# A change to a kernel

A Trainium2 kernel in raw Bass. Each change is traced through the code before it is run; then its result is given, and at the end why.

## The inputs

The reference program's inputs, by name, type and shape:

~~~text
L0_attn_hidden_states: float32 [2, 2048, 1024]
L0_attn_w_qkv: float32 [1536, 1024]
L0_attn_b_qkv: float32 [1536]
L0_attn_w_dense: float32 [1024, 1024]
L0_attn_b_dense: float32 [1024]
L0_ffn_W: float32 [1024, 1024]
L0_ffn_b: float32 [1024]
L0_ffn_A: float32 [1024, 32]
L0_ffn_Bmat: float32 [32, 1024]
L0_ffn_LiMEs: float32 [8, 32]
~~~

## The kernel

This version passes the check below. Parts that the changes do not touch are left out, as marked.

~~~python
from contextlib import ExitStack
import concourse.bass as bass
from concourse import mybir
ALU = mybir.AluOpType
ACT = mybir.ActivationFunctionType
F32 = mybir.dt.float32
F16 = mybir.dt.float16
BF16 = mybir.dt.bfloat16
AX = mybir.AxisListType
RMAX = bass.bass_isa.ReduceOp.max
P = 128
B, S, D = 2, 2048, 1024
KC = D // P
N_KV, QH, HD = 8, 4, 32
HALF = HD // 2
GROUPS = B * N_KV
TG = 512
STEPS = B * S // TG
E, RANK = 8, 32
NQK = N_KV * (QH + 1) * HD
# ... lines 21 to 27 stand in the diff
SM_SCALE = 1.0 / HD
ALPHA_OVER_RANK = 16.0 / RANK
WS = 256.0
CS = 256.0
SHIFT = 2048.0
NEG = -1.0e30
LOWEST = -3.0e38
LN_EPS = 1e-5
SCALE_EPS = 1e-6
ONES_ROW = 256.0
# ... lines 38 to 43 stand in the diff
def is_vertical(block):
    return (block + 1) % VERT == 0
def max_banks(t):
    banks = []
# ... lines 48 to 51 left out
    full, rest = n // PSUM_BANK, n % PSUM_BANK
# ... lines 53 to 63 left out
        pieces = [(BLK * oldest, BLK)]
        pieces += [(BLK * j, BLK) for j in range(oldest) if is_vertical(j)]
        banks.append(dict(t=t, heads=list(range(QH)), pieces=pieces, seg=full,
                          mask=None if is_vertical(oldest) else "late queries"))
# ... lines 68 to 149 left out
    begin, at = {}, 0
# ... lines 151 to 197 left out
        now = [o for o in options if o[0] <= pe]
# ... lines 199 to 270 left out
def mk_recurrent_d1(nc, x, w1, b_qk, b_v, w_out, b_out, b_ffn, adapter_out, limes, limes_t, rope, consts, out):
    q_parts = nc.dram_tensor("q_parts", [2, N_KV + 1, P, B * S], F16).ap()
    k_parts = nc.dram_tensor("k_parts", [2, N_KV + 1, HD, B * S], F16).ap()
    v_parts = nc.dram_tensor("v_parts", [N_KV + 1, B, P, NT * HD], F32).ap()
    xt_parts = nc.dram_tensor("xt_parts", [2, STEPS, P, KC * TG], F16).ap()
    ctx_parts = nc.dram_tensor("ctx_parts", [2, GROUPS, NCH, P, TG], F16).ap()
    with ExitStack() as whole:
        def keep(name, shape, dt):
            return whole.enter_context(nc.sbuf_tensor(name, shape, dt))
        ident32 = keep("ident32", [P, P], F32)
        ident16 = keep("ident16", [P, P], F16)
        ident_bf = keep("ident_bf", [P, P], BF16)
        pair_odd = keep("pair_odd", [P, P], F32)
        mask_q = keep("mask_q", [P, P], BF16)
        mask_k = keep("mask_k", [P, P], BF16)
        mask_early = keep("mask_early", [P, BLK], BF16)
        mask_late = keep("mask_late", [P, BLK], BF16)
        zstack = keep("zstack", [P, B * S], F16)
# ... lines 289 to 310 stand in the diff
        def sem(name):
            return ctx.enter_context(nc.semaphore(name))
# ... lines 313 to 319 stand in the diff
        eps = sb("eps", [P, 1], F32)
        xin = [sb(f"xin{i}", [P, TT, D], F32) for i in range(2)]
        stats = sb("stats", [P, TT, 12], F32)
        moments = sb("moments", [P, TT, 2], F32)
        deviation = sb("deviation", [P, TT], F32)
        rstd = sb("rstd", [P, TT], F32)
        xt_hi = [sb(f"xt_hi{i}", [P, KC, TG], F16) for i in range(2)]
        xt_lo = [sb(f"xt_lo{i}", [P, KC, TG], F16) for i in range(2)]
        raw = [sb(f"raw{i}", [P, TG], F32) for i in range(2)]
        by_cos = [sb(f"by_cos{i}", [P, TG], F32) for i in range(2)]
        by_sin = [sb(f"by_sin{i}", [P, TG], F32) for i in range(2)]
        rotated = [sb(f"rotated{i}", [P, TG], F32) for i in range(2)]
        r_hi = [sb(f"r_hi{i}", [P, TG], F16) for i in range(2)]
        r_lo = [sb(f"r_lo{i}", [P, TG], F16) for i in range(2)]
# ... lines 334 to 339 stand in the diff
        w_loaded = [sem(f"w_loaded{i}") for i in range(STAGES)]
        w_hi_done = sem("w_hi_done")
        w_lo_done = sem("w_lo_done")
        zeroed = sem("zeroed")
        pad_stored = sem("pad_stored")
        x_loaded = [sem(f"x_loaded{i}") for i in range(2)]
        stats_done = sem("stats_done")
# ... lines 347 to 351 left out
        xt_hi_done = sem("xt_hi_done")
        xt_lo_done = sem("xt_lo_done")
        xt_stored = [sem(f"xt_stored{i}") for i in range(2)]
# ... lines 355 to 360 stand in the diff
        r_hi_done = sem("r_hi_done")
        r_lo_done = sem("r_lo_done")
# ... lines 363 to 374 stand in the diff
            return 2 * r + s
        def tokens(r, s):
            return bass.ds(r * TG + s * S, TG)
# ... lines 378 to 386 left out
        def _(sp):
            sp.dma_start(cpack[:, :], consts).then_inc(c_loaded, 16)
            w_v = w1.rearrange("(k p) n -> p k n", p=P)
            for n, (c, w) in enumerate(pieces):
                if n >= STAGES:
# ... lines 392 to 411 stand in the diff
                            if f < N_KV:
                                sp.dma_start(q_parts[part, f, :, tokens(r, s)], half[f % 2][:, :]).then_inc(r_stored[f % 2], 16)
                                continue
                            for a in range(2):
# ... lines 416 to 434 stand in the diff
                    for f in range(NF):
                        k = step_of(r, s) * NF + f
                        pool.wait_ge(parts_done, RING0 + k + 1)
                        pool.wait_ge(r_lo_done, k + 1)
                        nc.gpsimd.tensor_tensor(rotated[f % 2][:, :], by_cos[f % 2][:, :], by_sin[f % 2][:, :],
                                                ALU.add).then_inc(rotated_done, 1)
        @block.scalar
        def _(act):
            x_v = x.rearrange("(i t p) d -> i t p d", t=TT, p=P)
            def load_x(r, s):
                for t in range(TT):
                    act.dma_start(xin[s][:, t, :], x_v[s * NCH + r, t]).then_inc(x_loaded[s], 16)
            def split_weights(n):
                c, w = pieces[n]
                act.wait_ge(w_loaded[n % STAGES], 16 * (n // STAGES + 1))
                nc.scalar.activation(w1_hi[:, :, c:c + w], wstage[n % STAGES][:, :, 0:w], ACT.Copy,
                                     scale=WS).then_inc(w_hi_done, 1)
            def deviate(r, s):
                act.wait_ge(moments_done, (step_of(r, s) + 1) * TT)
                nc.scalar.activation(deviation[:, :], moments[:, :, 1], ACT.Sqrt,
                                     bias=eps[:, 0:1]).then_inc(deviation_done, 1)
            def split_xt(r, s, k):
                if k == 0:
                    act.wait_ge(projected, (step_of(r, s) + 1) * (NF + TT))
                    act.wait_ge(xt_stored[s], STORED0 + 32 * r)
# ... lines 460 to 465 stand in the diff
            for n in range(EARLY):
                split_weights(n)
            deviate(0, 0)
            load_x(0, 1)
            for k in range(KC):
                split_xt(0, 0, k)
                if EARLY + k < len(pieces):
# ... lines 473 to 480 stand in the diff
                    before = sum(16 * stores_of(i) for i in range(f % 2, f, 2))
                    act.wait_ge(r_stored[f % 2], STORED0 + step_of(r, s) * STEP_STORES[f % 2] + before)
                    nc.scalar.activation(r_hi[f % 2][:, :], rotated[f % 2][:, :], ACT.Copy).then_inc(r_hi_done, 1)
                for s in range(B):
                    more = not (last and s == 1)
# ... lines 486 to 503 stand in the diff
            def split_weights(n):
                c, w = pieces[n]
# ... lines 506 to 518 stand in the diff
                    nc.vector.bn_aggr(moments[:, t, :], stats[:, t, :]).then_inc(moments_done, 1)
                dve.wait_ge(deviation_done, n)
                nc.vector.reciprocal(rstd[:, :], deviation[:, :]).then_inc(rstd_done, 1)
                dve.wait_ge(rstd_done, n)
                for t in range(TT):
                    nc.vector.tensor_scalar(xin[s][:, t, :], xin[s][:, t, :], moments[:, t, 0:1], rstd[:, t:t + 1],
                                            ALU.subtract, ALU.mult).then_inc(xn_done, 1)
            def split_xt(r, s, k):
                dve.wait_ge(xt_hi_done, step_of(r, s) * KC + k + 1)
                nc.vector.tensor_tensor(xt_lo[s][:, k, :], TURN[k % 2][:, :], xt_hi[s][:, k, :],
# ... lines 529 to 537 stand in the diff
            for dst, at, w in ((ident32, 0, P), (ident16, 0, P), (ident_bf, 0, P), (pair_odd, P, P),
# ... lines 539 to 544 stand in the diff
            for k in range(KC):
                split_xt(0, 0, k)
                if EARLY + k < len(pieces):
# ... lines 548 to 555 stand in the diff
                    nc.vector.tensor_tensor(r_lo[f % 2][:, :], rotated[f % 2][:, :], r_hi[f % 2][:, :],
# ... lines 557 to 594 stand in the diff
            def turn(r, s, k):
                n = step_of(r, s)
                if k == 0:
                    pe.wait_ge(xn_done, (n + 1) * TT)
                pe.wait_ge(xt_lo_done, n * KC + k + 1)
                for t in range(TT):
                    last = nc.tensor.transpose(TURN[k % 2][:, t * P:(t + 1) * P],
                                               xin[s][:, t, k * P:(k + 1) * P], ident32[:, :])
                last.then_inc(turned, 1)
            pe.sem_inc(projected, PROJ0)
# ... lines 605 to 651 stand in the diff
        u = sb("u", [P, NTOK * E], F32)
        logits = sb("logits", [P, NTOK, E], F32)
        work = sb("work", [P, NTOK, E], F32)
        probs = sb("probs", [P, NTOK, E], F32)
        equal = sb("equal", [P, NTOK, E], F32)
        m1 = sb("m1", [P, NTOK], F32)
        m2 = sb("m2", [P, NTOK], F32)
# ... lines 659 to 758 stand in the diff
            step(nc.vector.tensor_scalar(u[:, :], banks[1][:, 0:NTOK * E], half_inv[:, 0:1], None, ALU.mult))
            step(nc.vector.scalar_tensor_tensor(logits[:, :, :].rearrange("p t e -> p (t e)"),
                                                banks[1][:, NTOK * E:2 * NTOK * E], half_inv[:, 1:2], u[:, :],
# ... lines 762 to 768 stand in the diff
            step(nc.vector.tensor_reduce(m1[:, :], probs[:, :, :], AX.X, ALU.max))
            step(nc.vector.tensor_tensor(equal[:, :, :], probs[:, :, :], wide(m1), ALU.is_equal))
            step(nc.vector.tensor_reduce(ties[:, :], equal[:, :, :], AX.X, ALU.add))
            step(nc.vector.scalar_tensor_tensor(work[:, :, :].rearrange("p t e -> p (t e)"),
                                                equal[:, :, :].rearrange("p t e -> p (t e)"), -2.0,
                                                probs[:, :, :].rearrange("p t e -> p (t e)"), ALU.mult, ALU.add))
            step(nc.vector.tensor_reduce(m2[:, :], work[:, :, :], AX.X, ALU.max))
            step(nc.vector.tensor_scalar(ties[:, :], ties[:, :], 2.0, None, ALU.is_ge))
# ... lines 777 to 800 stand in the diff
    UNITS = len([1 for o in order if o[0] == "values"])
    BANKS = len([1 for o in order if o[0] in ("bank", "row")])
    LEAD_BANKS = len([1 for k, _ in lead if k in ("bank", "row")])
# ... lines 804 to 809 left out
    with ExitStack() as ctx:
        def sb(name, shape, dt):
            return ctx.enter_context(nc.sbuf_tensor(name, shape, dt))
        def sem(name):
            return ctx.enter_context(nc.semaphore(name))
# ... lines 815 to 830 left out
        MAXB, SCOREB, CTXB, SUMB = banks[0:3], banks[3:6], banks[6], banks[7]
# ... lines 832 to 1225 left out
def finish(nc, x, xt_parts, ctx_parts, w_hi, w_lo, zstack, bstack, b_out, out, banks):
    TT, NH = TG // P, D // PSUM_BANK
    PAIRS = TT * NH
    with ExitStack() as ctx:
        def sb(name, shape, dt):
            return ctx.enter_context(nc.sbuf_tensor(name, shape, dt))
        def sem(name):
            return ctx.enter_context(nc.semaphore(name))
# ... lines 1234 to 1236 left out
        bias = sb("bias", [P, D], F32)
# ... lines 1238 to 1241 left out
        GATEB, DENSEB = banks[0:4], banks[4:8]
# ... lines 1243 to 1308 left out
        def _(dve):
# ... lines 1310 to 1312 left out
            with dve.Fori(0, STEPS // 2) as r:
                for n in range(2 * PAIRS):
# ... lines 1315 to 1322 left out
                    nc.vector.tensor_tensor(gated[n % 2][:, :], dense[n % 2][:, :], gate[n % 2][:, :],
                                            ALU.mult).then_inc(gated_done, 1)
        @block.tensor
        def _(pe):
            pe.sem_inc(dense_full, FULL0)
            with pe.Fori(0, STEPS // 2) as r:
                def gates(n):
# ... lines 1330 to 1338 left out
                    nc.tensor.matmul(GATEB[n % 4][:, :], zstack[0:ZROWS, bass.ds(r * TG + s * S + t * P, P)],
                                     bstack[0:ZROWS, cols], start=False, stop=True).then_inc(gate_full, 1)
                def outputs(n):
# ... lines 1342 to 1350 left out
                    last.then_inc(dense_full, 1)
# ... lines 1352 to 1356 left out
def kernel(L0_attn_hidden_states, L0_attn_w_qkv, L0_attn_b_qkv, L0_attn_w_dense, L0_attn_b_dense,
# ... lines 1358 to 1362 left out
    bias = np.asarray(L0_attn_b_qkv).reshape(N_KV, QH + 2, 2, HALF)
    w_q = w[:, :QH].transpose(0, 2, 1, 3, 4).reshape(N_KV * QH * HD, D)
    b_q = bias[:, :QH].transpose(0, 2, 1, 3).reshape(-1)
    w_k = w[:, QH].reshape(2, N_KV // 2, 2, HALF, D).transpose(0, 2, 1, 3, 4).reshape(N_KV * HD, D)
    b_k = bias[:, QH].reshape(2, N_KV // 2, 2, HALF).transpose(0, 2, 1, 3).reshape(-1)
# ... lines 1368 to 1374 stand in the diff
    angle = np.arange(S, dtype=f32)[None, :] * inv_freq[:, None]
    cos, sin = np.cos(angle.astype(np.float64)), np.sin(angle.astype(np.float64))
    rope = np.stack([np.tile(cos, (2 * QH, 1)), np.concatenate([np.tile(sin, (QH, 1)), np.tile(-sin, (QH, 1))])], axis=1)
    i = np.arange(P)
    later = np.where(i[None, :] > i[:, None], NEG, 0.0)
    consts = np.concatenate([np.eye(P), i[:, None] == 2 * (i[None, :] // 2) + 1, later, later.T,
# ... lines 1381 to 1403 left out
~~~

## The check

Each version is built for the chip and then run in the instruction-level simulator with its race detector on. The run must end, and the outputs must be finite and agree with the reference within bounds. A version can fail by a data race, a semaphore race, a deadlock, NaN or inf, wrong values, a read of memory that it has not written, or a refusal by the build. The simulator fills memory that was never written with NaN and refuses most reads of bytes that still belong to an earlier tile.

## Change 1, to the kernel above

~~~diff
--- before.py
+++ after.py
@@ -21,7 +21,8 @@
 NF = NQK // P
 NV = N_KV * HD
 NAT = E + RANK
-W1N = NQK + NV + NAT
+NVA = NV + NAT
+W1N = NVA + NQK
 BLK, LOCAL, VERT = 64, 16, 8
 NT = S // P
 NCH = S // TG
@@ -38,6 +39,7 @@
 PSUM_BANK = 512
 STACK = 3 * HD
 ZROWS = 3 * RANK + 3
+STAGES = 4
 MAXRING, SCORERING, PROBRING, ADDRING = 3, 3, 6, 2
 GROUP = 3
 HOP, PLACING, LEAD, RESERVE = 200.0, 3500.0, 5000, 3000
@@ -289,22 +291,25 @@
         bstack = keep("bstack", [P, D], F16)
         banks = [whole.enter_context(nc.psum_tensor(f"bank{i}", [P, PSUM_BANK], F32)) for i in range(8)]
         with ExitStack() as stage:
-            natural = stage.enter_context(nc.sbuf_tensor("natural", [P, B * NT, NAT], F32))
-            project(nc, x, w1, b_qk, b_v, rope, consts, q_parts, k_parts, xt_parts, ident32, ident16,
-                    ident_bf, pair_odd, mask_q, mask_k, mask_early, mask_late, v_parts, natural, banks)
-            route(nc, limes, limes_t, adapter_out, b_ffn, natural, ident32, pair_odd, zstack, bstack, banks)
+            stages = stage.enter_context(nc.sbuf_tensor("stages", [P, STAGES, KC * P], F32))
+            both = stage.enter_context(nc.sbuf_tensor("both", [P, 2, B * NT * E], F32))
+            project(nc, x, w1, b_qk, b_v, rope, consts, limes_t, adapter_out, b_ffn, q_parts, k_parts, xt_parts,
+                    v_parts, ident32, ident16, ident_bf, pair_odd, mask_q, mask_k, mask_early, mask_late,
+                    stages, both, zstack, bstack, banks)
+            route(nc, limes, stages, both, ident32, pair_odd, zstack, banks)
         with ExitStack() as stage:
             w_hi = stage.enter_context(nc.sbuf_tensor("w_hi", [P, 2 * KC, D], F16))
             w_lo = stage.enter_context(nc.sbuf_tensor("w_lo", [P, 2 * KC, D], F16))
             attend(nc, q_parts, k_parts, v_parts, ctx_parts, w_out, w_hi, w_lo, ident16, ident_bf,
                    mask_q, mask_k, mask_early, mask_late, banks)
             finish(nc, x, xt_parts, ctx_parts, w_hi, w_lo, zstack, bstack, b_out, out, banks)
-def project(nc, x, w1, b_qk, b_v, rope, consts, q_parts, k_parts, xt_parts, ident32, ident16,
-            ident_bf, pair_odd, mask_q, mask_k, mask_early, mask_late, v_parts, natural, banks):
+def project(nc, x, w1, b_qk, b_v, rope, consts, limes_t, adapter_out, b_ffn, q_parts, k_parts, xt_parts,
+            v_parts, ident32, ident16, ident_bf, pair_odd, mask_q, mask_k, mask_early, mask_late,
+            stages, both, zstack, bstack, banks):
     WP = P
-    pieces = [(c, min(WP, W1N - c)) for c in range(0, W1N, WP)]
+    pieces = [(c, min(WP, NVA - c)) for c in range(0, NVA, WP)] + [(c, WP) for c in range(NVA, W1N, WP)]
+    NVP = len(pieces) - NF
     TT = TG // P
-    STAGES = 3
     with ExitStack() as ctx:
         def sb(name, shape, dt):
             return ctx.enter_context(nc.sbuf_tensor(name, shape, dt))
@@ -313,7 +318,13 @@
         cpack = sb("cpack", [P, 4 * P + 2 * BLK], F32)
         w1_hi = sb("w1_hi", [P, KC, W1N], F16)
         w1_lo = sb("w1_lo", [P, KC, W1N], F16)
-        wstage = [sb(f"wstage{i}", [P, KC, WP], F32) for i in range(STAGES)]
+        wstage = [stages[:, i, :].rearrange("p (k n) -> p k n", n=WP) for i in range(STAGES)]
+        z_t = stages[0:RANK, :, :].rearrange("p a n -> p (a n)")
+        natural_z = [sb(f"natural_z{i}", [P, TT, RANK], F32) for i in range(2)]
+        z_step = [sb(f"z_step{i}", [RANK, TG], F32) for i in range(2)]
+        lim_t = sb("lim_t", [RANK, E], F32)
+        rest, amat, brow = stages[0:1, 0:2, :], stages[0:RANK, 2, :], stages[0:1, 3, :]
+        bparts = sb("bparts", [1, 3, D], F16)
         bqk = sb("bqk", [P, NF], F32)
         bv = sb("bv", [P, NV + NAT], F32)
         table = sb("table", [P, 2, S], F32)
@@ -334,6 +345,7 @@
         vst = [sb(f"vst{i}", [P, N_KV, TT * HD], F32) for i in range(2)]
         zero16, zero32 = xt_hi[1], vst[1]
         TURN, PROJ = banks[0:2], banks[2:6]
+        ZB, DELTAB = banks[6], banks[7]
         c_loaded = sem("c_loaded")
         small_loaded = sem("small_loaded")
         c_ready = sem("c_ready")
@@ -355,6 +367,13 @@
         projected = sem("projected")
         raw_done = sem("raw_done")
         v_done = sem("v_done")
+        z_turned = sem("z_turned")
+        z_copied = sem("z_copied")
+        delta_full = sem("delta_full")
+        delta_out = sem("delta_out")
+        adapter_loaded = sem("adapter_loaded")
+        b_steps = sem("b_steps")
+        b_placed = sem("b_placed")
         v_stored = [sem(f"v_stored{i}") for i in range(2)]
         parts_done = sem("parts_done")
         rotated_done = sem("rotated_done")
@@ -363,12 +382,14 @@
         r_stored = [sem(f"r_stored{i}") for i in range(2)]
         LO0 = 2
         PROJ0 = 2 * (NF + TT)
-        V0 = TT
+        RAW0 = 4
         RING0 = 2
         STORED0 = 64
         PADS = 5 * 16
+        B_STEPS = 6
         EARLY = 3
-        TURN_AT = 4
+        TURN_AT = 6
+        Z_AT, DELTA_AT = 8, 11
         def following(r, s):
             return (r, 1) if s == 0 else (r + 1, 0)
         def step_of(r, s):
@@ -392,20 +413,30 @@
                     sp.wait_ge(w_lo_done, n - STAGES + 1)
                 sp.dma_start(wstage[n % STAGES][:, :, 0:w], w_v[:, :, c:c + w]).then_inc(w_loaded[n % STAGES], 16)
                 if n == STAGES:
+                    sp.dma_start(lim_t[:, :], limes_t).then_inc(small_loaded, 16)
                     sp.dma_start(bqk[:, :], b_qk).then_inc(small_loaded, 16)
                     sp.dma_start(bv[:, :], b_v.partition_broadcast(P)).then_inc(small_loaded, 16)
                     sp.dma_start(table[:, :, :], rope).then_inc(small_loaded, 16)
-            sp.wait_ge(zeroed, 1)
+            sp.wait_ge(zeroed, 2)
             for part in range(2):
                 sp.dma_start(q_parts[part, N_KV, :, 0:S], zero16[:, 0:NCH, :].rearrange("p a b -> p (a b)")).then_inc(pad_stored, 16)
                 sp.dma_start(k_parts[part, N_KV, :, 0:S], zero16[0:HD, 0:NCH, :].rearrange("p a b -> p (a b)")).then_inc(pad_stored, 16)
             sp.dma_start(v_parts[N_KV, 0], zero32[:, 0:N_KV // 2, :].rearrange("p a b -> p (a b)")).then_inc(pad_stored, 16)
+            sp.wait_ge(w_lo_done, len(pieces))
+            sp.dma_start(amat, adapter_out).then_inc(adapter_loaded, 16)
+            sp.dma_start(brow, b_ffn).then_inc(adapter_loaded, 16)
+            sp.wait_ge(b_steps, B_STEPS)
+            for i in range(3):
+                sp.dma_start(bstack[3 * RANK + i:3 * RANK + i + 1, :], bparts[0:1, i, :]).then_inc(b_placed, 16)
             def body(r, _):
                 for s in range(B):
                     sp.wait_ge(xt_lo_done, LO0 + (step_of(r, s) + 1) * KC)
                     for part, xt in enumerate((xt_hi, xt_lo)):
                         sp.dma_start(xt_parts[part, s * NCH + r],
                                      xt[s][:, :, :].rearrange("p k t -> p (k t)")).then_inc(xt_stored[s], 16)
+                    sp.wait_ge(v_done, (step_of(r, s) + 1) * TT)
+                    sp.dma_start(v_parts[0:N_KV, s, :, bass.ds(r * TT * HD, TT * HD)].rearrange("g p x -> p g x"),
+                                 vst[s][:, :, :]).then_inc(v_stored[s], 16)
                     for f in range(NF):
                         sp.wait_ge(r_lo_done, RING0 + step_of(r, s) * NF + f + 1)
                         for part, half in enumerate((r_hi, r_lo)):
@@ -416,19 +447,21 @@
                                 sp.dma_start(k_parts[part, (f - N_KV) * QH:(f - N_KV + 1) * QH,
                                                      a * HALF:(a + 1) * HALF, tokens(r, s)],
                                              half[f % 2][a * QH * HALF:(a + 1) * QH * HALF, :]).then_inc(r_stored[f % 2], 16)
-                    sp.wait_ge(v_done, V0 + (step_of(r, s) + 1) * TT)
-                    sp.dma_start(v_parts[0:N_KV, s, :, bass.ds(r * TT * HD, TT * HD)].rearrange("g p x -> p g x"),
-                                 vst[s][:, :, :]).then_inc(v_stored[s], 16)
             for_all_steps(sp, body)
             sp.wait_ge(pad_stored, PADS)
+            sp.wait_ge(b_placed, 48)
             for s in range(2):
                 sp.wait_ge(v_stored[s], 16 + 16 * NCH)
                 sp.wait_ge(xt_stored[s], STORED0 + 32 * NCH)
                 sp.wait_ge(r_stored[s], STORED0 + STEP_STORES[s] * STEPS)
         @block.gpsimd
         def _(pool):
-            nc.gpsimd.memset(zero16[:, :, :], 0.0)
+            nc.gpsimd.memset(zero16[:, :, :], 0.0).then_inc(zeroed, 1)
+            pool.wait_ge(zeroed, 1)
             nc.gpsimd.memset(zero32[:, :, :], 0.0).then_inc(zeroed, 1)
+            pool.wait_ge(zeroed, 2)
+            nc.gpsimd.memset(zstack[3 * RANK:ZROWS, :], ONES_ROW).then_inc(zeroed, 1)
+            pool.wait_ge(zeroed, 3)
             pool.sem_inc(rotated_done, RING0)
             with pool.Fori(0, NCH) as r:
                 for s in range(B):
@@ -460,6 +493,8 @@
                 act.wait_ge(turned, step_of(r, s) * KC + k + 1)
                 nc.scalar.activation(xt_hi[s][:, k, :], TURN[k % 2][:, :], ACT.Copy).then_inc(xt_hi_done, 1)
             load_x(0, 0)
+            act.sem_inc(raw_done, RAW0)
+            act.sem_inc(z_copied, 1)
             for i in range(2):
                 act.sem_inc(r_stored[i], STORED0)
                 act.sem_inc(xt_stored[i], STORED0)
@@ -473,8 +508,9 @@
                     split_weights(EARLY + k)
             for n in range(EARLY + KC, len(pieces)):
                 split_weights(n)
-            act.wait_ge(small_loaded, 48)
+            act.wait_ge(small_loaded, 64)
             act.wait_ge(pad_stored, PADS)
+            act.wait_ge(w_lo_done, len(pieces))
             def body(r, last):
                 def split_rotated(s, f):
                     act.wait_ge(rotated_done, RING0 + step_of(r, s) * NF + f + 1)
@@ -486,18 +522,24 @@
                     if not last:
                         act.wait_ge(turned, (step_of(r, s) + 1) * KC)
                         load_x(r + 1, s)
-                    if more:
-                        deviate(*following(r, s))
-                    for i in range(NF + TT):
+                    for i in range(TT + NF):
+                        f = i - TT
+                        if f == 0 and more:
+                            deviate(*following(r, s))
                         if more and TURN_AT <= i < TURN_AT + KC:
                             split_xt(*following(r, s), i - TURN_AT)
-                        if i < NF:
+                        if i == Z_AT + 1:
+                            act.wait_ge(z_turned, step_of(r, s) + 1)
+                            nc.scalar.activation(z_step[s][:, :], ZB[0:RANK, :], ACT.Copy)
+                            nc.scalar.activation(z_t[:, tokens(r, s)], ZB[0:RANK, :], ACT.Copy).then_inc(z_copied, 1)
+                        if f >= 0:
                             act.wait_ge(projected, PROJ0 + step_of(r, s) * (NF + TT) + i + 1)
-                            act.wait_ge(parts_done, step_of(r, s) * NF + i + 1)
-                            nc.scalar.activation(raw[i % 2][:, :], PROJ[(s * (NF + TT) + i) % 4][:, :], ACT.Identity,
-                                                 bias=bqk[:, i:i + 1], scale=1.0 / WS).then_inc(raw_done, 1)
-                        if 0 < i <= NF:
-                            split_rotated(s, i - 1)
+                            act.wait_ge(parts_done, step_of(r, s) * NF + f + 1)
+                            nc.scalar.activation(raw[f % 2][:, :], PROJ[(s * (NF + TT) + i) % 4][:, :], ACT.Identity,
+                                                 bias=bqk[:, f:f + 1], scale=1.0 / WS).then_inc(raw_done, 1)
+                        if f > 0:
+                            split_rotated(s, f - 1)
+                    split_rotated(s, NF - 1)
             for_all_steps(act, body)
         @block.vector
         def _(dve):
@@ -506,13 +548,14 @@
                 dve.wait_ge(w_hi_done, n + 1)
                 nc.vector.scalar_tensor_tensor(w1_lo[:, :, c:c + w], wstage[n % STAGES][:, :, 0:w], WS,
                                                w1_hi[:, :, c:c + w], ALU.mult, ALU.subtract).then_inc(w_lo_done, 1)
+            def take_stats(r, s, t):
+                if t == 0:
+                    dve.wait_ge(x_loaded[s], 16 * TT * r + 16 * TT)
+                for i in range(2):
+                    nc.vector.bn_stats(stats[:, t, 6 * i:6 * i + 6],
+                                       xin[s][:, t, i * 512:(i + 1) * 512]).then_inc(stats_done, 1)
             def normalise(r, s):
                 n = step_of(r, s) + 1
-                dve.wait_ge(x_loaded[s], 16 * TT * r + 16 * TT)
-                for t in range(TT):
-                    for i in range(2):
-                        nc.vector.bn_stats(stats[:, t, 6 * i:6 * i + 6],
-                                           xin[s][:, t, i * 512:(i + 1) * 512]).then_inc(stats_done, 1)
                 dve.wait_ge(stats_done, n * 2 * TT)
                 nc.vector.memset(rstd[:, :], 0.0)
                 for t in range(TT):
@@ -529,9 +572,9 @@
                                         ALU.subtract).then_inc(xt_lo_done, 1)
             nc.vector.memset(eps[:, :], LN_EPS)
             dve.sem_inc(xt_lo_done, LO0)
-            dve.sem_inc(v_done, V0)
             dve.sem_inc(parts_done, RING0)
             dve.sem_inc(r_lo_done, RING0)
+            dve.sem_inc(delta_out, 1)
             dve.sem_inc(v_stored[0], 16)
             dve.sem_inc(v_stored[1], 16)
             dve.wait_ge(c_loaded, 16)
@@ -539,6 +582,8 @@
                                (mask_q, 2 * P, P), (mask_k, 3 * P, P), (mask_early, 4 * P, BLK),
                                (mask_late, 4 * P + BLK, BLK)):
                 nc.vector.tensor_copy(dst[:, :], cpack[:, at:at + w]).then_inc(c_ready, 1)
+            for t in range(TT):
+                take_stats(0, 0, t)
             normalise(0, 0)
             for n in range(EARLY):
                 split_weights(n)
@@ -548,8 +593,23 @@
                     split_weights(EARLY + k)
             for n in range(EARLY + KC, len(pieces)):
                 split_weights(n)
-            dve.wait_ge(small_loaded, 48)
+            dve.wait_ge(small_loaded, 64)
             dve.wait_ge(pad_stored, PADS)
+            dve.wait_ge(adapter_loaded, 32)
+            steps = [0]
+            def step(ins):
+                steps[0] += 1
+                ins.then_inc(b_steps, 1)
+                dve.wait_ge(b_steps, steps[0])
+            step(nc.vector.tensor_copy(bparts[:, 0, :], brow))
+            step(nc.vector.tensor_tensor(rest[:, 0, :], brow, bparts[:, 0, :], ALU.subtract))
+            step(nc.vector.tensor_copy(bparts[:, 1, :], rest[:, 0, :]))
+            step(nc.vector.tensor_tensor(rest[:, 1, :], rest[:, 0, :], bparts[:, 1, :], ALU.subtract))
+            step(nc.vector.tensor_copy(bparts[:, 2, :], rest[:, 1, :]))
+            step(nc.vector.tensor_scalar(bstack[0:RANK, :], amat, WS, None, ALU.mult))
+            nc.vector.tensor_scalar(bstack[RANK:2 * RANK, :], amat, WS, None, ALU.mult)
+            nc.vector.scalar_tensor_tensor(bstack[2 * RANK:3 * RANK, :], amat, WS, bstack[0:RANK, :],
+                                           ALU.mult, ALU.subtract)
             def body(r, last):
                 def split_rotated(s, f):
                     dve.wait_ge(r_hi_done, step_of(r, s) * NF + f + 1)
@@ -557,38 +617,45 @@
                                             ALU.subtract).then_inc(r_lo_done, 1)
                 for s in range(B):
                     more = not (last and s == 1)
-                    if more:
-                        normalise(*following(r, s))
                     now = bass.ds(r * TG, TG)
-                    for n in range(NF + TT):
+                    tile = (s * NCH + r) * TT
+                    for n in range(TT + NF):
+                        f = n - TT
+                        if f < 0:
+                            dve.wait_ge(projected, PROJ0 + step_of(r, s) * (NF + TT) + n + 1)
+                            bank = PROJ[(s * (NF + TT) + n) % 4]
+                            if n == 0:
+                                dve.wait_ge(v_stored[s], 16 * r + 16)
+                            nc.vector.scalar_tensor_tensor(
+                                vst[s][:, :, n * HD:(n + 1) * HD],
+                                bank[:, 0:NV].rearrange("p (g d) -> p g d", d=HD), 1.0 / WS,
+                                bv[:, 0:NV].rearrange("p (g d) -> p g d", d=HD), ALU.mult, ALU.add)
+                            nc.vector.scalar_tensor_tensor(both[:, 0, bass.ds((tile + n) * E, E)], bank[:, NV:NV + E],
+                                                           1.0 / WS, bv[:, NV:NV + E], ALU.mult, ALU.add)
+                            nc.vector.tensor_scalar(natural_z[s][:, n, :], bank[:, NV + E:NVA], 1.0 / WS, None,
+                                                    ALU.mult).then_inc(v_done, 1)
+                            if more:
+                                take_stats(*following(r, s), n)
+                            continue
+                        if f == 0 and more:
+                            normalise(*following(r, s))
                         if more and TURN_AT <= n < TURN_AT + KC:
                             split_xt(*following(r, s), n - TURN_AT)
-                        if n < NF:
-                            k = step_of(r, s) * NF + n
-                            dve.wait_ge(raw_done, k + 1)
-                            dve.wait_ge(rotated_done, k + 1)
-                            i = n % 2
-                            nc.vector.tensor_tensor(by_cos[i][:, :], raw[i][:, :], table[:, 0, now], ALU.mult)
-                            nc.vector.tensor_tensor(by_sin[i][64:P, :], raw[i][0:64, :], table[0:64, 1, now], ALU.mult)
-                            nc.vector.tensor_tensor(by_sin[i][0:64, :], raw[i][64:P, :], table[64:P, 1, now],
-                                                    ALU.mult).then_inc(parts_done, 1)
-                            if n:
-                                split_rotated(s, n - 1)
-                            continue
-                        t = n - NF
-                        dve.wait_ge(projected, PROJ0 + step_of(r, s) * (NF + TT) + n + 1)
-                        bank = PROJ[(s * (NF + TT) + n) % 4]
-                        if t == 0:
-                            dve.wait_ge(v_stored[s], 16 * r + 16)
-                        nc.vector.scalar_tensor_tensor(
-                            vst[s][:, :, t * HD:(t + 1) * HD],
-                            bank[:, 0:NV].rearrange("p (g d) -> p g d", d=HD), 1.0 / WS,
-                            bv[:, 0:NV].rearrange("p (g d) -> p g d", d=HD), ALU.mult, ALU.add)
-                        nc.vector.scalar_tensor_tensor(natural[:, (s * NCH + r) * TT + t, :], bank[:, NV:NV + NAT],
-                                                       1.0 / WS, bv[:, NV:NV + NAT], ALU.mult,
-                                                       ALU.add).then_inc(v_done, 1)
-                        if t == 0:
-                            split_rotated(s, NF - 1)
+                        if n == DELTA_AT + 1:
+                            dve.wait_ge(delta_full, step_of(r, s) + 1)
+                            nc.vector.tensor_scalar(both[:, 1, bass.ds(tile * E, TT * E)], DELTAB[:, 0:TT * E], 1.0,
+                                                    None, ALU.mult).then_inc(delta_out, 1)
+                        k = step_of(r, s) * NF + f
+                        dve.wait_ge(raw_done, RAW0 + k + 1)
+                        dve.wait_ge(rotated_done, k + 1)
+                        i = f % 2
+                        nc.vector.tensor_tensor(by_cos[i][:, :], raw[i][:, :], table[:, 0, now], ALU.mult)
+                        nc.vector.tensor_tensor(by_sin[i][64:P, :], raw[i][0:64, :], table[0:64, 1, now], ALU.mult)
+                        nc.vector.tensor_tensor(by_sin[i][0:64, :], raw[i][64:P, :], table[64:P, 1, now],
+                                                ALU.mult).then_inc(parts_done, 1)
+                        if f:
+                            split_rotated(s, f - 1)
+                    split_rotated(s, NF - 1)
             for_all_steps(dve, body)
         @block.tensor
         def _(pe):
@@ -605,47 +672,61 @@
             pe.wait_ge(c_ready, 8)
             for k in range(KC):
                 turn(0, 0, k)
+            pe.wait_ge(small_loaded, 64)
             def body(r, last):
                 for s in range(B):
                     n = step_of(r, s)
                     pe.wait_ge(xt_lo_done, LO0 + (n + 1) * KC)
-                    for i in range(NF + TT):
+                    for i in range(TT + NF):
+                        f = i - TT
                         if not (last and s == 1) and TURN_AT <= i < TURN_AT + KC:
                             turn(*following(r, s), i - TURN_AT)
-                        if s == 0 and not last and i <= NF:
-                            pe.wait_ge(w_lo_done, i + 1 if i < NF else len(pieces))
-                        if i < 4:
-                            pe.wait_ge(v_done, n * TT + i + 1)
+                        if i == Z_AT:
+                            pe.wait_ge(v_done, (n + 1) * TT)
+                            pe.wait_ge(z_copied, n + 1)
+                            for t in range(TT):
+                                mm = nc.tensor.matmul(ZB[0:RANK, t * P:(t + 1) * P], natural_z[s][:, t, :],
+                                                      ident32[:, :], start=(t == 0), stop=(t == TT - 1))
+                            mm.then_inc(z_turned, 1)
+                        if i == DELTA_AT:
+                            pe.wait_ge(z_copied, n + 2)
+                            pe.wait_ge(delta_out, n + 1)
+                            for t in range(TT):
+                                mm = nc.tensor.matmul(DELTAB[:, t * E:(t + 1) * E], z_step[s][:, t * P:(t + 1) * P],
+                                                      lim_t[:, :], start=(t == 0), stop=(t == TT - 1))
+                            mm.then_inc(delta_full, 1)
+                        if s == 0 and not last:
+                            pe.wait_ge(w_lo_done, NVP if f < 0 else NVP + f + 1)
+                        if TT <= i < 2 * TT:
+                            pe.wait_ge(v_done, n * TT + i - TT + 1)
                         else:
-                            pe.wait_ge(raw_done, n * NF + i - 3)
+                            pe.wait_ge(raw_done, n * NF + i + 1 if i < TT else RAW0 + n * NF + i - 2 * TT + 1)
                         dst = PROJ[(s * (NF + TT) + i) % 4]
                         for k in range(KC):
-                            if i < NF:
-                                cols = slice(i * P, (i + 1) * P)
+                            if f >= 0:
+                                cols = slice(NVA + f * P, NVA + (f + 1) * P)
                                 pairs = ((w1_hi[:, k, cols], xt_hi[s][:, k, :]), (w1_hi[:, k, cols], xt_lo[s][:, k, :]),
                                          (w1_lo[:, k, cols], xt_hi[s][:, k, :]))
                                 width = TG
                             else:
-                                toks = slice((i - NF) * P, (i - NF + 1) * P)
-                                pairs = ((xt_hi[s][:, k, toks], w1_hi[:, k, NQK:W1N]), (xt_hi[s][:, k, toks], w1_lo[:, k, NQK:W1N]),
-                                         (xt_lo[s][:, k, toks], w1_hi[:, k, NQK:W1N]))
-                                width = NV + NAT
+                                toks = slice(i * P, (i + 1) * P)
+                                pairs = ((xt_hi[s][:, k, toks], w1_hi[:, k, 0:NVA]), (xt_hi[s][:, k, toks], w1_lo[:, k, 0:NVA]),
+                                         (xt_lo[s][:, k, toks], w1_hi[:, k, 0:NVA]))
+                                width = NVA
                             for m, (stay, move) in enumerate(pairs):
                                 mm = nc.tensor.matmul(dst[:, 0:width], stay, move, start=(k == 0 and m == 0),
                                                       stop=(k == KC - 1 and m == 2))
                         mm.then_inc(projected, 1)
             for_all_steps(pe, body)
-def route(nc, limes, limes_t, adapter_out, b_ffn, natural, ident32, pair_odd, zstack, bstack, banks):
+def route(nc, limes, stages, both, ident32, pair_odd, zstack, banks):
     NTOK = B * NT
     with ExitStack() as ctx:
         def sb(name, shape, dt):
             return ctx.enter_context(nc.sbuf_tensor(name, shape, dt))
         def sem(name):
             return ctx.enter_context(nc.semaphore(name))
+        z_t = stages[0:RANK, :, :].rearrange("p a n -> p (a n)")
         lim = sb("lim", [E, RANK], F32)
-        lim_t = sb("lim_t", [RANK, E], F32)
-        z_t = sb("z_t", [RANK, STEPS, TG], F32)
-        both = sb("both", [P, 2, NTOK * E], F32)
         tops = sb("tops", [P, 2], F32)
         top_all = sb("top_all", [P, 2], F32)
         half_inv = sb("half_inv", [P, 2], F32)
@@ -659,100 +740,70 @@
         ties = sb("ties", [P, NTOK], F32)
         weights = sb("weights", [P, NTOK, E], F32)
         w_t = sb("w_t", [E, STEPS, TG], F32)
-        zp = sb("zp", [RANK, 2, TG], F32)
-        amat = sb("amat", [RANK, D], F32)
-        brow = sb("brow", [1, D], F32)
-        rest = sb("rest", [1, 2, D], F32)
-        bparts = sb("bparts", [1, 3, D], F16)
+        zp = sb("zp", [RANK, STEPS, TG], F32)
         loaded = sem("loaded")
-        b_steps = sem("b_steps")
-        b_placed = sem("b_placed")
-        pe_step = sem("pe_step")
-        act_step = sem("act_step")
-        dve_step = sem("dve_step")
+        paired = sem("paired")
+        w_turned = sem("w_turned")
+        mixes = sem("mixes")
+        exps_done = sem("exps_done")
+        w_copied = sem("w_copied")
+        hi_copied = sem("hi_copied")
         reduced = sem("reduced")
-        mixed = sem("mixed")
-        zstacked = sem("zstacked")
+        reduced_tops = sem("reduced_tops")
+        all_reduced = sem("all_reduced")
+        steps_done = sem("steps_done")
+        weighted = sem("weighted")
+        zp_done = sem("zp_done")
         block = ctx.enter_context(nc.Block())
         @block.sync
         def _(sp):
             sp.dma_start(lim[:, :], limes).then_inc(loaded, 16)
-            sp.dma_start(lim_t[:, :], limes_t).then_inc(loaded, 16)
-            sp.dma_start(amat[:, :], adapter_out).then_inc(loaded, 16)
-            sp.dma_start(brow[:, :], b_ffn).then_inc(loaded, 16)
-            sp.wait_ge(b_steps, 5)
-            for i in range(3):
-                sp.dma_start(bstack[3 * RANK + i:3 * RANK + i + 1, :], bparts[0:1, i, :]).then_inc(b_placed, 16)
-            sp.wait_ge(b_placed, 48)
         @block.tensor
         def _(pe):
-            pe.wait_ge(loaded, 64)
-            for i in range(STEPS):
-                for t in range(TG // P):
-                    last = nc.tensor.matmul(banks[i][0:RANK, t * P:(t + 1) * P], natural[:, i * 4 + t, E:NAT],
-                                            ident32[:, :], start=(t == 0), stop=(t == 3))
-                last.then_inc(pe_step, 1)
-            pe.wait_ge(act_step, STEPS)
-            for t in range(NTOK):
-                last = nc.tensor.matmul(banks[0][:, t * E:(t + 1) * E], z_t[:, t // 4, (t % 4) * P:(t % 4 + 1) * P],
-                                        lim_t[:, :], start=(t == 0), stop=(t == NTOK - 1))
-            last.then_inc(pe_step, 1)
-            pe.wait_ge(dve_step, 2)
             nc.tensor.matmul(banks[1][:, :], pair_odd[:, :], both[:, :, :].rearrange("p a n -> p (a n)"),
-                             start=True, stop=True).then_inc(pe_step, 1)
-            pe.wait_ge(mixed, 1)
+                             start=True, stop=True).then_inc(paired, 1)
+            pe.wait_ge(loaded, 16)
+            pe.wait_ge(weighted, 1)
             for i in range(STEPS):
                 for t in range(TG // P):
                     last = nc.tensor.matmul(banks[i][0:E, t * P:(t + 1) * P], weights[:, i * 4 + t, :],
                                             ident32[:, :], start=(t == 0), stop=(t == 3))
-                last.then_inc(pe_step, 1)
+                last.then_inc(w_turned, 1)
             for i in range(STEPS):
-                pe.wait_ge(act_step, STEPS + 3 + i)
+                pe.wait_ge(w_copied, i + 1)
                 nc.tensor.matmul(banks[i][0:RANK, :], lim[:, :], w_t[:, i, :], start=True,
-                                 stop=True).then_inc(pe_step, 1)
+                                 stop=True).then_inc(mixes, 1)
         @block.scalar
         def _(act):
+            act.wait_ge(reduced, 1)
+            nc.scalar.activation(work[:, :, :], work[:, :, :], ACT.Exp).then_inc(exps_done, 1)
+            act.wait_ge(reduced, 2)
+            nc.scalar.activation(logits[:, :, :], equal[:, :, :], ACT.Exp, scale=-2.0).then_inc(exps_done, 1)
             for i in range(STEPS):
-                act.wait_ge(pe_step, i + 1)
-                nc.scalar.activation(z_t[:, i, :], banks[i][0:RANK, :], ACT.Copy).then_inc(act_step, 1)
-            act.wait_ge(reduced, 1)
-            nc.scalar.activation(work[:, :, :], work[:, :, :], ACT.Exp).then_inc(act_step, 1)
-            act.wait_ge(reduced, 2)
-            nc.scalar.activation(logits[:, :, :], equal[:, :, :], ACT.Exp, scale=-2.0).then_inc(act_step, 1)
+                act.wait_ge(w_turned, i + 1)
+                nc.scalar.activation(w_t[:, i, :], banks[i][0:E, :], ACT.Copy).then_inc(w_copied, 1)
             for i in range(STEPS):
-                act.wait_ge(pe_step, STEPS + 2 + i + 1)
-                nc.scalar.activation(w_t[:, i, :], banks[i][0:E, :], ACT.Copy).then_inc(act_step, 1)
+                act.wait_ge(zp_done, i + 1)
+                toks = slice(i * TG, (i + 1) * TG)
+                nc.scalar.activation(zstack[0:RANK, toks], zp[:, i, :], ACT.Copy).then_inc(hi_copied, 1)
+                nc.scalar.activation(zstack[2 * RANK:3 * RANK, toks], zp[:, i, :], ACT.Copy)
         @block.gpsimd
         def _(pool):
-            pool.wait_ge(dve_step, 3)
-            nc.gpsimd.partition_all_reduce(top_all[:, :], tops[:, :], P, RMAX).then_inc(zstacked, 1)
+            pool.wait_ge(reduced_tops, 1)
+            nc.gpsimd.partition_all_reduce(top_all[:, :], tops[:, :], P, RMAX).then_inc(all_reduced, 1)
         @block.vector
         def _(dve):
             count = [0]
             def step(ins):
                 count[0] += 1
-                ins.then_inc(b_steps, 1)
-                dve.wait_ge(b_steps, count[0])
+                ins.then_inc(steps_done, 1)
+                dve.wait_ge(steps_done, count[0])
             def wide(t):
                 return t[:, :].unsqueeze(2).to_broadcast([P, NTOK, E])
-            dve.wait_ge(loaded, 64)
-            step(nc.vector.tensor_copy(bparts[:, 0, :], brow[:, :]))
-            step(nc.vector.tensor_tensor(rest[:, 0, :], brow[:, :], bparts[:, 0, :], ALU.subtract))
-            step(nc.vector.tensor_copy(bparts[:, 1, :], rest[:, 0, :]))
-            step(nc.vector.tensor_tensor(rest[:, 1, :], rest[:, 0, :], bparts[:, 1, :], ALU.subtract))
-            step(nc.vector.tensor_copy(bparts[:, 2, :], rest[:, 1, :]))
-            step(nc.vector.tensor_scalar(bstack[0:RANK, :], amat[:, :], WS, None, ALU.mult))
-            nc.vector.tensor_scalar(bstack[RANK:2 * RANK, :], amat[:, :], WS, None, ALU.mult)
-            nc.vector.scalar_tensor_tensor(bstack[2 * RANK:3 * RANK, :], amat[:, :], WS, bstack[0:RANK, :],
-                                           ALU.mult, ALU.subtract)
-            nc.vector.memset(zstack[3 * RANK:ZROWS, :], ONES_ROW)
-            nc.vector.tensor_copy(both[:, 0, :].rearrange("p (t e) -> p t e", e=E), natural[:, :, 0:E]).then_inc(dve_step, 1)
-            dve.wait_ge(pe_step, STEPS + 1)
-            nc.vector.tensor_copy(both[:, 1, :], banks[0][:, 0:NTOK * E]).then_inc(dve_step, 1)
-            dve.wait_ge(pe_step, STEPS + 2)
+            dve.wait_ge(paired, 1)
             nc.vector.tensor_reduce(tops[:, :], banks[1][:, :].rearrange("p (a n) -> p a n", a=2), AX.X, ALU.max,
-                                    apply_absolute_value=True).then_inc(dve_step, 1)
-            dve.wait_ge(zstacked, 1)
+                                    apply_absolute_value=True).then_inc(reduced_tops, 1)
+            dve.wait_ge(all_reduced, 1)
             step(nc.vector.tensor_scalar(top_all[:, :], top_all[:, :], SCALE_EPS, None, ALU.max))
             step(nc.vector.reciprocal(half_inv[:, :], top_all[:, :]))
             step(nc.vector.tensor_scalar(half_inv[:, :], half_inv[:, :], 0.5, None, ALU.mult))
@@ -762,7 +813,7 @@
                                                 ALU.mult, ALU.add))
             step(nc.vector.tensor_reduce(m1[:, :], logits[:, :, :], AX.X, ALU.max))
             nc.vector.tensor_tensor(work[:, :, :], logits[:, :, :], wide(m1), ALU.subtract).then_inc(reduced, 1)
-            dve.wait_ge(act_step, STEPS + 1)
+            dve.wait_ge(exps_done, 1)
             step(nc.vector.tensor_reduce(m2[:, :], work[:, :, :], AX.X, ALU.add))
             step(nc.vector.reciprocal(m2[:, :], m2[:, :]))
             step(nc.vector.tensor_tensor(probs[:, :, :], work[:, :, :], wide(m2), ALU.mult))
@@ -777,24 +828,25 @@
             step(nc.vector.tensor_tensor(ties[:, :], ties[:, :], m1[:, :], ALU.mult))
             step(nc.vector.tensor_tensor(m2[:, :], m2[:, :], ties[:, :], ALU.max))
             nc.vector.tensor_tensor(equal[:, :, :], probs[:, :, :], wide(m2), ALU.subtract).then_inc(reduced, 1)
-            dve.wait_ge(act_step, STEPS + 2)
+            dve.wait_ge(exps_done, 2)
             step(nc.vector.tensor_scalar(logits[:, :, :], logits[:, :, :], 1.0, None, ALU.add))
             step(nc.vector.reciprocal(logits[:, :, :], logits[:, :, :]))
             step(nc.vector.tensor_tensor(work[:, :, :], probs[:, :, :], logits[:, :, :], ALU.mult))
             step(nc.vector.tensor_reduce(m1[:, :], work[:, :, :], AX.X, ALU.add))
             step(nc.vector.tensor_scalar(m1[:, :], m1[:, :], 1e-9, None, ALU.add))
             step(nc.vector.reciprocal(m1[:, :], m1[:, :]))
-            nc.vector.tensor_tensor(weights[:, :, :], work[:, :, :], wide(m1), ALU.mult).then_inc(mixed, 1)
+            nc.vector.tensor_tensor(weights[:, :, :], work[:, :, :], wide(m1), ALU.mult).then_inc(weighted, 1)
+            def low_part(i):
+                toks = slice(i * TG, (i + 1) * TG)
+                dve.wait_ge(hi_copied, i + 1)
+                nc.vector.tensor_tensor(zstack[RANK:2 * RANK, toks], zp[:, i, :], zstack[0:RANK, toks], ALU.subtract)
             for i in range(STEPS):
-                dve.wait_ge(pe_step, 2 * STEPS + 2 + i + 1)
-                toks = slice(i * TG, (i + 1) * TG)
-                step(nc.vector.scalar_tensor_tensor(zp[:, i % 2, :], banks[i][0:RANK, :], ALPHA_OVER_RANK,
-                                                    z_t[:, i, :], ALU.mult, ALU.mult))
-                step(nc.vector.tensor_copy(zstack[0:RANK, toks], zp[:, i % 2, :]))
-                nc.vector.tensor_copy(zstack[2 * RANK:3 * RANK, toks], zp[:, i % 2, :])
-                nc.vector.tensor_tensor(zstack[RANK:2 * RANK, toks], zp[:, i % 2, :], zstack[0:RANK, toks], ALU.subtract)
-            nc.vector.tensor_copy(m1[:, :], m2[:, :]).then_inc(mixed, 1)
-            dve.wait_ge(mixed, 2)
+                dve.wait_ge(mixes, i + 1)
+                nc.vector.scalar_tensor_tensor(zp[:, i, :], banks[i][0:RANK, :], ALPHA_OVER_RANK,
+                                               z_t[:, i * TG:(i + 1) * TG], ALU.mult, ALU.mult).then_inc(zp_done, 1)
+                if i:
+                    low_part(i - 1)
+            low_part(STEPS - 1)
 def attend(nc, q_parts, k_parts, v_parts, ctx_parts, w_out, w_hi, w_lo, ident16, ident_bf,
            mask_q, mask_k, mask_early, mask_late, banks):
     order, lead = attention_order()
@@ -1368,7 +1420,7 @@
     w_v = w[:, QH + 1].reshape(NV, D)
     b_v = np.concatenate([bias[:, QH + 1].reshape(-1), np.asarray(L0_ffn_b)[:E], np.zeros(RANK, np.float32)]).reshape(1, -1)
     ffn_w = np.asarray(L0_ffn_W)
-    w1 = np.concatenate([w_q.T, w_k.T, w_v.T, ffn_w[:E].T, np.asarray(L0_ffn_A)], axis=1)
+    w1 = np.concatenate([w_v.T, ffn_w[:E].T, np.asarray(L0_ffn_A), w_q.T, w_k.T], axis=1)
     w_out = np.concatenate([np.asarray(L0_attn_w_dense).T, ffn_w.T], axis=0)
     f32 = np.float32
     inv_freq = (1.0 / 1000000.0 ** (np.arange(0, HD, 2) / HD)).astype(f32)
~~~

### Trace

1. Hunks in order.
- Constants: `NVA = 296`, `W1N = 1576` and `STAGES = 4`. The v/router/adapter columns move to 0:296 and q/k to 296:1576.
- `stages` and `both` become shared by `project` and `route`. `natural` goes, and `z_t`, `rest`, `amat` and `brow` become views of `stages`.
- New SBUF: `natural_z`, `z_step`, `lim_t`, `bparts`. New banks: `ZB`=6, `DELTAB`=7. New semaphores: `z_turned`, `z_copied`, `delta_full`, `delta_out`, `adapter_loaded`, `b_steps`, `b_placed`.
- `V0` goes, `RAW0 = 4` comes, `TURN_AT = 6`.
- SP: `lim_t` load, adapter loads, bias rows, earlier v store.
- Pool: three counted memsets.
- Act, DVE, PE: v tiles first, then q/k; z transposes at 8, delta at 11.
- `route`: loads and z work removed, semaphores split, zstack copies moved to Act.
- Host: `w1` columns reordered.

2. Pieces. Columns 0, 128 and 256 (width 40) give NVP=3, then ten pieces of 128 start at 296, so there are 13. `n == STAGES` occurs at n=4, and four DMAs give `small_loaded` 64. Load n=4 waits `w_lo_done` 1, which frees slot 0; n=12 waits 9. PE waits 3 for v tiles and 3+f+1 for q/k. The host order `w_v, ffn_w, A, w_q, w_k` matches NV=256, E=8, RANK=32. `b_v` has zeros in its last 32 entries, so dropping the z bias changes nothing.

3. Are the aliases of `stages` ordered? SP writes `amat` (slot 2) and `brow` (slot 3) after `wait_ge(w_lo_done, len(pieces))`, and each w_lo follows its w_hi. DVE writes `rest` in slots 0 and 1 after `adapter_loaded` 32, hence after all w_lo. Act writes `z_t` columns 0:512 at step 0 after `z_turned` 1. That needs `v_done` 4, which DVE raises after all its preamble reads. Step 1 writes 2048:2560, over `amat`. The two uncounted bstack operations precede the v_done operations on DVE's strict FIFO, so the v_done chain closes this.

4. Bias rows. Six counted `step` calls match `B_STEPS = 6`. The SP DMAs read `bparts` after that and fill bstack rows 96 to 98; DVE writes rows 0:96. `b_placed` 48 is waited. `rest` and `brow` both start at partition 0, and `amat` and `bstack[0:RANK]` too, so no DVE input pair spans quadrants.

5. Pads. `zeroed` goes 1, 2, 3, each increment behind a Pool wait. SP waits 2, so both zero buffers are complete. The third memset writes zstack rows 96:99, which nobody else writes. Act and DVE wait `pad_stored` 80 before step 1 data enters `xt_hi[1]` or `vst[1]`.

6. PROJ ring. A step has 14 groups, and bank = (14n+i)%4 because 28 is a multiple of 4. For i<4 the previous user is f=6+i of step n-1. The required raw_done is 4+10(n-1)+6+i+1 = 10n+i+1, exactly the wait. At n=0 the waits are 1..4, met by `act.sem_inc(raw_done, RAW0)`. For i=4..7 the wait is v_done 4n+i-3, tile i-4. For i=8 it is 4+10n+1, f=0. At the last step i=13 waits 4+70+6=80, f=5. All four banks are evacuated before reuse.

7. Z ring. PE at i=8 waits v_done 4n+4 and `z_copied` n+1; the first trip is met by the initial 1, and step 7 needs 8. Act at i=9 waits `z_turned` n+1, copies twice, and increments on the second copy. PE at i=11 waits n+2, so both FIFO copies are finished. Could `z_step[s]` be overwritten while delta n-2 reads it? Matmuls complete in program order, as the Trainium skill's TensorE page states, and z_turned n+1 follows delta n-2. `natural_z[s]` is covered likewise by `projected`. Shapes: [128,32] with [128,128] gives [32,128]; [32,128] with [32,8] gives [128,8].

8. First-matmul flags. In ZB and DELTAB the t=0 matmul clears the bank's bits and t=1..3 write disjoint columns with clear bits, so they overwrite. The Trainium skill's PSUM page gives this as a working idiom. `delta_out` starts at 1; PE waits n+1 and DVE reads after `delta_full` n+1. No reader meets a writer in bank 6 or 7.

9. Deadlock over the moved turns? PE i=6 turns k=0 and needs xn_done 4(n+2). DVE normalises at n=4 and Act deviates at i=4, both before needing anything beyond group 4. PE i=8 turn k=2 waits xt_lo_done 8(n+1)+3; with LO0=2 this needs only k=0, done at DVE n=6. That requires raw f=1, from group 5. PE i=11 turn k=5 needs k=3, at DVE n=9; its z_copied comes at Act i=9. DVE n=12 needs delta from PE i=11. Turn k=7 falls at i=13, the last trip. Every wait points backwards.

10. SP: step n stores v after v_done 4(n+1); DVE's buffer wait 16r+16 needs only step n-2. Act's r_hi waits need earlier f stores, and the v tiles need none of them. No circle forms.

11. Statistics. `take_stats` counts 8 per step, and normalise waits 8 per step. x for (0,1) is loaded in the preamble; (r+1,0) is issued at the beginning of step (r,0). Stats are overwritten only after the previous bn_aggr, which the wait on deviation_done covers, and `moments` only after Act's read, which it covers too.

12. Route. `both` column (4(sNCH+r)+n)·8 matches the delta column 4(sNCH+r)·8, and z_t column rTG+sS equals i·TG. `paired`, `reduced_tops` and `all_reduced` order the maximum. `weighted` follows DVE's reads of bank 1 before PE overwrites it. `w_copied`, `mixes`, `zp_done` and `hi_copied` each count i+1; `zp` has eight slots, so no reuse.

13. Removed tail: `dve.wait_ge(mixed, 2)` is gone, and the last zstack copy and `low_part(7)` carry no increment. Does block exit finish them before attend reuses zp's bytes? The block's exit code is not printed. PE's first read of `both` also relies on it; the last delta write has a DVE r_lo_done increment behind it that SP waits on. This residual risk stays open, with no printed failure.

14. Space in project, bytes per partition: w1 50432, stages 16384, both 2048, cpack 2560, xin 32768, xt 32768, raw/cos/sin/rotated 16384, r 4096, vst 8192, table 16384, bqk+bv 1224, natural_z 1024, z_step 4096, lim_t 32, bparts 6144, small ones 260, kept 12544. The sum is 207340, against about 212800 usable: about 5500 remain.

15. Weighing: every traced ring and alias closes. The riskiest new access is Act's write of `z_t` over `amat`/`brow`, closed by `pe.wait_ge(v_done, (n + 1) * TT)` ahead of z_turned. What remains is the unseen block exit and the tight space. The forecast is a pass.

Verdict before the run: it passes the check (chance of passing: 79 in 100).

### Result

The version passed the check.

## Why change 1 passed

A near version failed with a data race:

~~~text
RaceCondition: Serialization hazard (Pool instruction with Q7 core 6 writing SBUF partitions 96-111 then Pool instruction with Q7 core 0 writing SBUF partitions 96-111): the earlier instruction is Pool instruction #6 and engine Pool is only synchronized with Pool instructions through #4 when the current instruction issues; two Q7 cores both reading, or both writing, the same 16 SBUF partitions at the same time can corrupt data and hang the Pool engine (seen on trn2 hardware). Make the Pool engine wait for the earlier instruction's completion before it issues the current one.
Earlier instruction:
[cut]
~~~

From that version to this one:

~~~diff
--- before.py
+++ after.py
@@ -418,5 +418,5 @@
                     sp.dma_start(bv[:, :], b_v.partition_broadcast(P)).then_inc(small_loaded, 16)
                     sp.dma_start(table[:, :, :], rope).then_inc(small_loaded, 16)
-            sp.wait_ge(zeroed, 1)
+            sp.wait_ge(zeroed, 2)
             for part in range(2):
                 sp.dma_start(q_parts[part, N_KV, :, 0:S], zero16[:, 0:NCH, :].rearrange("p a b -> p (a b)")).then_inc(pad_stored, 16)
@@ -457,7 +457,10 @@
         @block.gpsimd
         def _(pool):
-            nc.gpsimd.memset(zero16[:, :, :], 0.0)
+            nc.gpsimd.memset(zero16[:, :, :], 0.0).then_inc(zeroed, 1)
+            pool.wait_ge(zeroed, 1)
             nc.gpsimd.memset(zero32[:, :, :], 0.0).then_inc(zeroed, 1)
-            nc.gpsimd.memset(zstack[3 * RANK:ZROWS, :], ONES_ROW)
+            pool.wait_ge(zeroed, 2)
+            nc.gpsimd.memset(zstack[3 * RANK:ZROWS, :], ONES_ROW).then_inc(zeroed, 1)
+            pool.wait_ge(zeroed, 3)
             pool.sem_inc(rotated_done, RING0)
             with pool.Fori(0, NCH) as r:
~~~

The easiest break is among the Pool memsets. `zero16` and `zero32` start at partition 0, so partitions 96-111 belong to core 6. The new `memset(zstack[3 * RANK:ZROWS, :], ONES_ROW)` starts at 96, so counted from that start core 0 takes them. The destinations differ, but the rule, stated by the message, is that two Q7 cores must not both write the same 16 partitions at once. The Trainium skill's GPSIMD page adds that consecutive Pool instructions are no barrier between cores.

The near version issued the three memsets with no Pool wait. Its message gives core 6, then core 0, on 96-111, with instruction #6 unfinished and synchronisation only through #4. The pair is likely the `zero32` memset and the `zstack` memset; the instruction text is cut. Here `pool.wait_ge(zeroed, 2)` separates them.

`pool.wait_ge(zeroed, 3)` holds back the loop's full-height `tensor_tensor`, where core 6 would follow core 0; a version lacking only that wait was not run. The first wait separates two memsets with the same core map, as in the older kernel, which had no Pool write at start 96 there.

Since `zeroed` now rises after `zero16` too, SP's `sp.wait_ge(zeroed, 2)` keeps the pad stores behind both zero buffers.

On a chip. No chip run of this version is shown, and a pass in the simulator leaves that open.

The trace in hindsight. The forecast was right. Step 5 came nearest, but it looked at completeness of the zero buffers and at who writes rows 96:99; it never asked which Q7 core serves partitions 96-111, so the real risk was left unclosed. Its words "each increment behind a Pool wait" are false: the `zero16` memset's increment has no wait before it; only the second and third do.

The recounts in steps 2, 6, 9 and 14 hold, the 207340 bytes among them. The run settles for the check the doubts of steps 13 and 15, block exit and space. Step 13 rested on unprinted exit code. Step 15 named the `z_t` alias as riskiest, which does hold by the quoted wait.

To carry over. When a Pool instruction starting at a non-zero partition is added beside full-height Pool work, map its cores from its start partition and look for a Pool wait on completion both before and after it, even if the buffers differ.
